# A change to a kernel

A Trainium2 kernel in raw Bass for eight cores. Each change is traced through the code before it is run; then its result is given, and at the end why.

## The inputs

From the reference program:

~~~python
kernel_name = 'mk_conv_preact_d1_conv_nchw192_9b1ea6'
_drawn_inputs = setup_inputs
def setup_inputs(seed: int = 0):
    np.random.seed(seed)
    _w = jnp.asarray
    def _rec_inputs():
        import jax
        import jax.numpy as jnp
        _gk = jax.random.key(seed)
        x = -0.0002221 + 1 * jax.random.normal(jax.random.fold_in(_gk, 1), (2, 192, 256, 256), jnp.float32)
        return x
    x = _rec_inputs()
    def _L0_conv_setup():
        import jax, jax.numpy as jnp
        import numpy as np
        DIM = 192
        HEADS = 8
        EPS = 1e-12
        def _l2norm(t):
            n = jnp.sqrt(jnp.sum(t * t, axis=-1, keepdims=True))
            return t / jnp.maximum(n, EPS)
        key = jax.random.key(seed)
        k1, k2, k3, k4 = jax.random.split(key, 4)
        b, c, h, w = (2, DIM, 256, 256)
        x = jax.random.normal(k1, (b, c, h, w), dtype=jnp.float32)
        qkv_w = jax.random.normal(k2, (3 * c, c), dtype=jnp.float32) * (1.0 / np.sqrt(c))
        dw_w = jax.random.normal(k3, (3 * c, 1, 3, 3), dtype=jnp.float32) * (1.0 / 3.0)
        proj_w = jax.random.normal(k4, (c, c), dtype=jnp.float32) * (1.0 / np.sqrt(c))
        temperature = jnp.ones((HEADS, 1, 1), dtype=jnp.float32)
        return {'x': x, 'qkv_w': qkv_w, 'dw_w': dw_w, 'proj_w': proj_w, 'temperature': temperature}
    _L0_conv_all = _L0_conv_setup()
    _L0_conv_in = {k: v for k, v in _L0_conv_all.items() if k in ('qkv_w', 'dw_w', 'proj_w', 'temperature', )}
    del _L0_conv_all
    return {
        "x": x,
        "L0_conv_qkv_w": _L0_conv_in["qkv_w"],
        "L0_conv_dw_w": _L0_conv_in["dw_w"],
        "L0_conv_proj_w": _L0_conv_in["proj_w"],
        "L0_conv_temperature": _L0_conv_in["temperature"],
    }
def setup_inputs(seed=0):
    import zlib
    import numpy as np
    out = dict(_drawn_inputs(seed))
    spreads = {'L0_conv_temperature': (1.0, 0.2)}
    factors = {}
    for name, (base, spread) in spreads.items():
        noise = np.random.default_rng([zlib.crc32(name.encode()), seed]).standard_normal(out[name].shape)
        drawn = base * np.exp(spread * noise) if base else spread * noise
        out[name] = jnp.asarray(drawn.astype(out[name].dtype))
    for name, factor in factors.items():
        out[name] = (out[name] * factor).astype(out[name].dtype)
    return out
~~~

## The kernel

This version passes the check below. Parts that the changes do not touch are left out, as marked.

~~~python
from contextlib import ExitStack
import numpy as np
from concourse import mybir
ALU = mybir.AluOpType
ACT = mybir.ActivationFunctionType
F32 = mybir.dt.float32
AX_X = mybir.AxisListType.X
CORES = 8
P = 128
BATCH, C, H, W = 2, 192, 256, 256
HEADS, HC = 8, 24
CHUNKS = 8
ROWS1 = H // CHUNKS
ROW_GROUPS, CHUNK_GROUPS = 2, 2
ROWS2 = ROWS1 // ROW_GROUPS
OWN = CHUNKS // CHUNK_GROUPS
REST = C - P
SETS1, SETS2 = ROWS1 + 2, ROWS2 + 2
PAD = W + 2
LQ, LK = HC * OWN, HC * CHUNKS
GROUP = 32
MAIN_HEADS = P // GROUP
EXTRA = GROUP - HC
OUT_COLS = W + W // 2
LATE_HEADS = [6, 7, 4, 5]
HALF_HEADS = {"rest": [6, 7, 6, 7], "extra": [4, 5, 4, 5]}
GROUPS = 32
GN_EPS, NORM_EPS = 1e-5, 1e-12
BN = 512
GN_ROWS = 16
GN_CHUNK = GN_ROWS * W
GN_PER_PARTITION = C * H // P
GN_PARTS = [(r, GN_ROWS) for r in range(0, GN_PER_PARTITION, GN_ROWS)][:-1] + [
    (GN_PER_PARTITION - 16, 8), (GN_PER_PARTITION - 8, 4), (GN_PER_PARTITION - 4, 4)]
FOLD_AFTER = 17
FOLDED = 6 * sum(n for _, n in GN_PARTS[:FOLD_AFTER]) * W // BN - 3
X_SLOTS = CHUNKS + CHUNKS // 2
GN_RING = 4
BANK = 512
DMA = 16
TAPS = [(dy, dx) for dy in range(3) for dx in range(3)]
LAST = len(TAPS) - 1
CHUNK_HALVES, ROW_PAIRS = "own chunks, others", "even rows, odd rows"
TILES = {"k0": (8, C, None), "q0": (4, 0, None), "k_rest": (4, C + P, CHUNK_HALVES), "q_rest": (4, P, ROW_PAIRS),
         "v0": (8, 2 * C, None), "v_rest": (4, 2 * C + P, CHUNK_HALVES)}
NAMES = list(TILES)
SLOTS = {name: n for name, (n, _, _) in TILES.items()}
STAGE1, STAGE2 = NAMES[:4], NAMES[4:]
FIRST_SLOT = {name: sum(SLOTS[m] for m in NAMES[:i]) for i, name in enumerate(NAMES)}
ALL_SLOTS = sum(SLOTS.values())
QK_SLOTS = sum(SLOTS[m] for m in STAGE1)
USED_BY = {"k0": "v0", "q0": "v_rest"}
RING_OF = {v: k for k, v in USED_BY.items()} | {m: m for m in STAGE1}
DVE_TILES = ["k0", "q0", "k_rest"]
PRODUCTS = {m: 3 if m == "k0" else 2 for m in DVE_TILES + STAGE2}
def products(m, r):
    return 0 if r == 0 else min(2, PRODUCTS[m]) if r == 1 else PRODUCTS[m]
def tap_count(m, r, k):
    return sum(len(TAPS) - products(m, n) for n in range(r)) + k - products(m, r) + 1
def half_taps(m, half, k):
    return tap_count(m, ROWS2 - 1, k) + half * (len(TAPS) - products(m, ROWS2 - 1))
def made(m, r, n):
    return sum(products(m, i) for i in range(r)) + n + 1
def added(m, r, n):
    return sum(products(m, i) - 1 for i in range(r) if products(m, i)) + n
U_RING = {"k0": 4, "q0": 4, "k_rest": 4, "q_rest": 2}
def u_schedule():
    def fills(g):
        tiles = STAGE2 if g >= SETS1 else ["q_rest"] + DVE_TILES if g % 2 else DVE_TILES
        return [(g, m, j) for m in tiles for j in range(SLOTS[m] // 2)]
    first1 = fills(0) + fills(1) + fills(2)
    steps1 = [fills(r + 3) for r in range(ROWS1)]
    steps1[-1] += fills(SETS1 + 1)
    steps2 = [fills(SETS1 + r + 3) if r + 3 < SETS2 else [] for r in range(ROWS2 + 1)]
    steps2[0] = fills(SETS1 + 2) + steps2[0]
    return first1, steps1, steps2
def fill_groups(r, fills):
    return [fills[2 * n:2 * n + 2] for n in range(4)] + [fills[8:]]
def small_fill_schedule():
    order = []
    for r in range(ROWS1):
        order += [(m, r, j) for m in ("k0", "q0") for j in range(SLOTS[m] // 2)]
        if r % 2 == 0:
            order += [("q_rest", r, j) for j in range(2)]
        order += [("k_rest", r, j) for j in range(2)]
        if r == 1:
            order += [("bias", 0, 0)]
    return order
def late_schedule():
    order = [("attn", 0, j) for j in range(4)]
    for n in range(ROWS2):
        order += [(what, n, j) for what in ("attended", "projected") for j in range(4)]
    return order
FIRST_BANKS = [0, 1, 6, 7]
WARM_UP = 7
CAUGHT_UP = ROWS2 - 1
LAST_ROW = ROWS2 - 1
LATE_BANKS = 6
def attended_in(r):
    if r < 2:
        return []
    return [r - 2] if r < CAUGHT_UP else [r - 2, r - 1] if r == CAUGHT_UP else [r - 1]
def parted(r, fills):
    return [fills] if r == 2 else [fills[n:n + 2] for n in range(0, len(fills), 2)]
def conv_preact_core(nc, x_img, x_k, x_v, x_own, w_qkv_t, taps_in, proj_in, temperature, ident_in, group_avg_in, group_sel_in,
                     edge_mask_in, out):
    first_fills1, step_fills1, step_fills2 = u_schedule()
    u_order = first_fills1 + sum(step_fills1, []) + sum(step_fills2, [])
    u_index = {f: n for n, f in enumerate(u_order)}
    u_banks = [FIRST_BANKS[n % len(FIRST_BANKS)] if n < len(first_fills1) else n % 2 for n in range(len(u_order))]
    small_index = {f: n for n, f in enumerate(small_fill_schedule())}
    late_index = {f: n for n, f in enumerate(late_schedule())}
    def u_count(g, tile):
        return u_index[g, tile, SLOTS[tile] // 2 - 1] + 1
    def set_count(g):
        return max(n for f, n in u_index.items() if f[0] == g or f[:2] == (g + 1, "q_rest")) + 1
    def first_set(tile):
        return 0 if tile in STAGE1 else SETS1
    k_norms = nc.dram_tensor("k_norms", [C, CHUNKS], F32).ap()
    q_norms = nc.dram_tensor("q_norms", [C, OWN], F32).ap()
    with ExitStack() as ctx:
        nc.disable_value_cache = True
        ctx.enter_context(nc.allow_non_contiguous_dma("norms of a few KB are permuted"))
        def sb(name, shape, dt=F32):
            return ctx.enter_context(nc.sbuf_tensor(name, shape, dt))
        def sem(name):
            return ctx.enter_context(nc.semaphore(name))
        w_main, w_rest = sb("w_main", [P, 3 * C]), sb("w_rest", [P, 3 * C])
        taps = sb("taps", [P, len(TILES), 9])
# ... lines 130 to 142 left out
        x_ring = sb("x_ring", [P, 2, X_SLOTS, W])
        u_mem = sb("u_mem", [P, sum(U_RING[m] * SLOTS[m] for m in STAGE1) * PAD])
        conv_mem = sb("conv_mem", [P, 36, W])
        group_avg = conv_mem[:, 34, 0:P]
# ... lines 147 to 152 left out
        product_mem = sb("product_mem", [P, 16, W])
        u_start = {m: PAD * sum(U_RING[n] * SLOTS[n] for n in STAGE1[:i]) for i, m in enumerate(STAGE1)}
        u = {m: u_mem[:, u_start[o]:u_start[o] + U_RING[o] * SLOTS[m] * PAD].rearrange("p (q s w) -> p q s w", q=U_RING[o], w=PAD)
             for m, o in RING_OF.items()}
        def two(first, n):
            return [conv_mem[:, first:first + n], conv_mem[:, first + n:first + 2 * n]]
# ... lines 159 to 166 left out
        def conv_of(m, r):
            if m in STAGE1:
                return conv[m][r % 3]
            return conv[m][(r - 1) % 4] if r else conv[RING_OF[m]][(ROWS1 + r) % 3]
# ... lines 171 to 175 left out
        k_scale = u_mem[0:LQ, u_start["q_rest"]:u_start["q_rest"] + HEADS * LK].rearrange("p (h n) -> p h n", h=HEADS)
        at = u_mem[:, u_start["q_rest"]:u_start["q_rest"] + 2 * CHUNKS * P].rearrange("p (s n) -> p s n", n=P)
        at_main = at[:, 0:CHUNKS]
        at_half = {"rest": at[:, CHUNKS:CHUNKS + OWN], "extra": at[:, CHUNKS + OWN:]}
# ... lines 180 to 183 left out
        psum = ctx.enter_context(nc.psum_tensor("psum", [P, 8, BANK], F32))
        def small_bank(f):
            return psum[:, 2 + small_index[f] % 2, :]
        def late_bank(f):
            if f[:2] == ("projected", LAST_ROW) and f[2] >= 2:
                return psum[:, f[2] - 2, :]
            return psum[:, 2 + late_index[f] % LATE_BANKS, :]
# ... lines 191 to 196 left out
        u_ready, u_evac = sem("u_ready"), sem("u_evac")
# ... lines 198 to 214 left out
        CONSTS, LATE_CONSTS, EXTRA_COPIES = 6, 3, 12
        squares = [(m, r, part) for r in range(ROWS1) for m in STAGE1 if m != "q_rest" or r % 2 == 0 for part in range(SLOTS[m] // 4)]
        squared_at = {square: n + 1 for n, square in enumerate(squares)}
        def used(engine, m, r):
            engine.wait_ge(small_ready, small_index[m, r, SLOTS[m] // 2 - 1 if m != "q_rest" else 1] + 1)
            engine.wait_ge(squared, squared_at[m, r, SLOTS[m] // 4 - 1])
        block = ctx.enter_context(nc.Block())
        @block.sync
        def _(sp):
            x_gn = x_img.rearrange("c h w -> (c h) w").rearrange("(p r) w -> p r w", p=P)
            def gn_load(k):
                r, n = GN_PARTS[k]
                sp.dma_start(gn_in[k % GN_RING][:, 0:n * W], x_gn[:, r:r + n, :]).then_inc(gn_loaded[k % GN_RING], DMA)
            def load_set(g):
                if g >= 2:
                    sp.wait_ge(u_ready, set_count(g - 2))
                source, t = (x_k, g) if g < SETS1 else (x_v, g - SETS1)
                sp.dma_start(x_ring[:, g % 2, :, :], source[:, t, :, :]).then_inc(x_loaded[g % 2], DMA)
# ... lines 233 to 246 left out
            def copy_input(r):
                sp.dma_start(out[:, r], x_own[:, r]).then_inc(input_copied, DMA)
# ... lines 249 to 252 left out
            def load_proj():
                sp.wait_ge(taps_done["k_rest"], tap_count("k_rest", ROWS1 - 1, LAST))
                sp.dma_start(proj, proj_in).then_inc(proj_loaded, DMA)
            v0_extra = [((GROUP * j + HC, OWN * half), REST * half + (EXTRA * j if j < 3 else GROUP)) for half in range(2) for j in range(4)]
            v_rest_extra = [((REST * half + GROUP * j + HC, 0), REST * half + GROUP + EXTRA * (j + 1)) for half in range(2) for j in range(2)]
            def copy_extra(r, tile, sources, copied, px=slice(0, W)):
                for rows, to in sources:
                    sp.dma_start(v_extra[r % 2][to:to + EXTRA, :, px],
                                 conv_of(tile, r)[rows[0]:rows[0] + EXTRA, rows[1]:rows[1] + OWN, px]).then_inc(copied, DMA)
            def gather_extra(r):
                if r >= 2:
                    sp.wait_ge(attended_made, 4 * (r - 1))
                sp.wait_ge(taps_done["v0"], tap_count("v0", r, LAST))
                copy_extra(r, "v0", v0_extra, extra_copied[r % 2])
                sp.wait_ge(taps_done["v_rest"], tap_count("v_rest", r, LAST))
                copy_extra(r, "v_rest", v_rest_extra, extra_copied[r % 2])
            def gather_last():
                sp.wait_ge(attended_made, 4 * (LAST_ROW - 1))
                for e, copied in enumerate((extra_copied[LAST_ROW % 2], last_copied)):
                    sp.wait_ge(taps_done["v0"], half_taps("v0", e, LAST))
                    copy_extra(LAST_ROW, "v0", v0_extra, copied, slice(P * e, P * (e + 1)))
                    sp.wait_ge(taps_done["v_rest"], half_taps("v_rest", e, LAST))
                    copy_extra(LAST_ROW, "v_rest", v_rest_extra, copied, slice(P * e, P * (e + 1)))
            def store_norms():
                sp.wait_ge(norms_ready, 1)
                inv = nrm[:, 3]
                at = FIRST_SLOT
                sp.dma_start(k_norms[0:P, :], inv[:, at["k0"]:at["k0"] + CHUNKS]).then_inc(norms_stored, DMA)
                for half in range(2):
                    sp.dma_start(k_norms[P:C, OWN * half:OWN * (half + 1)],
                                 inv[REST * half:REST * (half + 1), at["k_rest"]:at["k_rest"] + CHUNKS // 2]).then_inc(norms_stored, DMA)
                sp.dma_start(q_norms[0:P, :], inv[:, at["q0"]:at["q0"] + OWN]).then_inc(norms_stored, DMA)
                for n in range(2):
                    sp.dma_start(q_norms[P:C, 2 * n:2 * n + 2],
                                 inv[REST * n:REST * (n + 1), at["q_rest"]:at["q_rest"] + 2]).then_inc(norms_stored, DMA)
                sp.wait_ge(norms_stored, 6 * DMA)
                sp.dma_start(row_scale[:, :], q_norms.rearrange("(h c) s -> (c s) h", h=HEADS)).then_inc(scales_loaded, DMA)
# ... lines 290 to 292 left out
            load_proj()
            for r in range(ROWS2 + 1):
                if r - 1 == LAST_ROW:
                    gather_last()
                elif r:
                    gather_extra(r - 1)
                if r + 4 < SETS2:
# ... lines 300 to 302 left out
            for q in range(2):
                sp.wait_ge(out_stored[q], DMA * ROWS2 // 2)
        @block.gpsimd
        def _(pool):
            def add_product(m, r, n):
                pool.wait_ge(product_made[m], made(m, r, n))
                pool.dma_start(conv_of(m, r), product_of[m], accum_op=ALU.add).then_inc(product_added[m], DMA)
            def add_products(tiles, r):
                for n in range(1, max(PRODUCTS[m] for m in tiles)):
                    for m in tiles:
                        if n < products(m, r):
                            add_product(m, r, n)
            def add_out(r):
                pool.wait_ge(late_evac, late_index["projected", r, 3] + (5 if r == LAST_ROW else 1))
                if r == 0:
                    pool.wait_ge(input_copied, DMA * ROWS2)
                pool.dma_start(out[:, r], result[:, r % 2], accum_op=ALU.add).then_inc(out_stored[r % 2], DMA)
            for r in range(1, ROWS1):
                add_products(DVE_TILES, r)
            add_products(STAGE2, 1)
            for r in range(ROWS2 + 1):
                if r + 2 < ROWS2:
                    add_products(STAGE2, r + 2)
                if r == 1:
                    pool.wait_ge(logits_ready, 1)
                    pool.memset(at, 0.0).then_inc(at_zeroed, 1)
                    pool.memset(logits_mem[0:LQ, HEADS * LK:], 0.0).then_inc(at_zeroed, 1)
                for n in attended_in(r):
                    add_out(n)
        @block.tensor
        def _(pe):
            pe.wait_ge(consts_loaded, CONSTS * DMA)
            pe.wait_ge(gn_dve, 1)
            pe.matmul(psum[:, 0, 0:2], group_avg[:, :], gn[:, 0:2], start=True, stop=True).then_inc(gn_pe, 1)
            pe.wait_ge(gn_dve, 2)
            pe.matmul(psum[:, 1, 0:2], group_sel[:, 0, :], gn[:, 4:6], start=True, stop=True)
            pe.matmul(psum[:, 1, 2:4], group_sel[:, 1, :], gn[:, 4:6], start=True, stop=True).then_inc(gn_pe, 1)
            for n in range(WARM_UP):
                pe.matmul(psum[:, 7, 0:W], group_avg[:, :], conv_mem[:, 35, :], start=n == 0, stop=n + 1 == WARM_UP)
            pe.wait_ge(gn_dve, 4)
            pe.wait_ge(weights_scaled, 2)
            def biases(tiles, bank, at=0):
                for i, m in enumerate(tiles, at):
                    n, col, halves = TILES[m]
                    rows, parts = (REST, 2) if halves else (P, 1)
                    for half in range(parts):
                        bias = bank[rows * half:rows * (half + 1), i:i + 1]
                        pe.matmul(bias, w_main[:, col:col + rows], gn_shift[:, 0:1], start=True, stop=False)
                        mm = pe.matmul(bias, w_rest[0:REST, col:col + rows], gn_shift[0:REST, 1:2], start=False, stop=True)
                return mm
            biases(STAGE1[:1], psum[:, 2, :]).then_inc(gn_pe, 1)
            seen, pairs, filled = set(), {}, {}
            def first_conv(fills):
                for pair in (fills[n:n + 2] for n in range(0, len(fills), 2)):
                    last = []
                    for g, m, j in pair:
                        f = u_index[g, m, j]
                        if g not in seen:
                            seen.add(g)
                            pe.wait_ge(x_loaded[g % 2], DMA * (g // 2 + 1))
                        before = [n for n in range(f) if u_banks[n] == u_banks[f]]
                        if before:
                            pe.wait_ge(u_evac, before[-1] + 1)
                        n, col, halves = TILES[m]
                        bank = psum[:, u_banks[f], :]
                        s = 4 * (j // 2) + j % 2
                        parts = [(bank, P, s, g)]
                        if halves == CHUNK_HALVES:
                            parts = [(bank[REST * half:REST * (half + 1)], REST, OWN * half + s, g) for half in range(2)]
                        elif halves == ROW_PAIRS:
                            parts = [(bank[REST * half:REST * (half + 1)], REST, s, g - 1 + half) for half in range(2)]
                        for to, width, s, x_set in parts:
                            pe.matmul(to, w_main[:, col:col + width], x_ring[:, x_set % 2, s:s + 3:2, :], start=True, stop=False)
                        last.append((parts, col))
                    for parts, col in last:
                        for to, width, s, x_set in parts:
                            rows, slot = slice(REST * (s % 2), REST * (s % 2 + 1)), CHUNKS + s // 2
                            mm = pe.matmul(to, w_rest[rows, col:col + width], x_ring[rows, x_set % 2, slot:slot + 2, :],
                                           start=False, stop=True)
                        mm.then_inc(u_ready, 1)
            def free_small(f):
                if "small" in pairs:
                    pe.wait_ge(pair_evac, 2 * pairs.pop("small"))
                if small_index[f] >= 2:
                    pe.wait_ge(small_evac, small_index[f] - 1)
                filled["small"] = small_index[f] + 1
            def tap_tiles(r, crossing, ahead, dy, start=False, stop=False):
                for dx in range(3):
                    for half in range(2):
                        bank, over = (3 - half, 1 - half) if crossing else (2 + half, ahead)
                        rows = slice(REST * half, REST * (half + 1))
                        for n in range(2):
                            mm = pe.matmul(psum[REST * n:REST * (n + 1), bank, :], diag[rows, 3 * dy + dx, :],
                                           u["q_rest"][rows, (r // 2 + over) % U_RING["q_rest"], 2 * n:2 * n + 2, dx:dx + W],
                                           start=start and dx == 0, stop=stop and dx == 2)
                return mm
            def convolve_row_pair(r, part):
                if part == 0:
                    if r == 0:
                        pe.wait_ge(diag_made, 1)
# ... lines 403 to 411 left out
            def convolved(m, r):
                if m in DVE_TILES:
                    pe.wait_ge(taps_done[m], tap_count(m, r, LAST))
                if m == "q_rest":
                    pe.wait_ge(pair_evac, 2 * (r // 2 + 1))
# ... lines 417 to 479 left out
            def free_late(f):
                if late_index[f] >= LATE_BANKS:
                    pe.wait_ge(late_evac, late_index[f] - LATE_BANKS + 1)
            def transpose_attn():
                pe.wait_ge(attn_ready, 1)
                pe.wait_ge(at_zeroed, 2)
                by_slot = logits_mem[0:LQ, :].rearrange("p (n s) -> p s n", s=CHUNKS)
                for j in range(4):
                    bank = late_bank(("attn", 0, j))
                    for i in range(OWN):
                        for g in range(4):
                            if j < 2:
                                h, s = g, OWN * j + i
                            else:
                                h, s = HALF_HEADS["rest" if j == 2 else "extra"][g], OWN * (g // 2) + i
                            mm = pe.matmul(bank[GROUP * g:GROUP * (g + 1), LQ * i:LQ * (i + 1)], by_slot[:, s, HC * h:HC * h + GROUP],
                                           ident[0:LQ, 0:LQ], start=True, stop=True)
                            if i == OWN - 1:
                                mm.then_inc(attn_transposed, 1)
            def attend_main(n):
                v0 = conv_of("v0", n)
                pe.wait_ge(taps_done["v0"], tap_count("v0", n, LAST))
                if n == 0:
                    pe.wait_ge(late_evac, 4)
                for s in range(CHUNKS):
                    for j in range(4):
                        f, rows = ("attended", n, j), slice(GROUP * j, GROUP * j + HC)
                        if s == 0:
                            free_late(f)
                        pe.matmul(late_bank(f)[:, 0:W], at_main[rows, s, :], v0[rows, s, :], start=s == 0, stop=s == CHUNKS - 1)
            def attend_half(n, phase):
                data = {"rest": conv_of("v_rest", n), "extra": v_extra[n % 2]}
                if phase == 0:
                    pe.wait_ge(taps_done["v_rest"], tap_count("v_rest", n, LAST))
                    pe.wait_ge(extra_copied[n % 2], EXTRA_COPIES * DMA * (n // 2 + 1))
                else:
                    pe.wait_ge(half_attended, 4 * (n + 1))
                for s in range(OWN):
                    for j in range(4):
                        part = "rest" if (j < 2) == (phase == 0) else "extra"
                        to = j if phase == 0 else (j + 2) % 4
                        rows = slice(GROUP * j, GROUP * j + HC)
                        mm = pe.matmul(late_bank(("attended", n, to))[:, W:2 * W], at_half[part][rows, s, :], data[part][rows, s, :],
                                       start=phase == 0 and s == 0, stop=phase == 1 and s == OWN - 1)
                        if s == OWN - 1:
                            mm.then_inc(attended_made if phase else half_attended, 1)
            def project(n):
                if n == 0:
                    pe.wait_ge(proj_loaded, DMA)
                order = [(h, j, half) for j in range(4) for half, h in enumerate((j, LATE_HEADS[j]))]
                for i, (h, j, half) in enumerate(order):
                    if half == 0:
                        pe.wait_ge(late_evac, late_index["attended", n, j] + 1)
                    for s in range(OWN):
                        f, rows = ("projected", n, s), slice(GROUP * s, GROUP * s + HC)
                        if i == 0:
                            free_late(f)
                        mm = pe.matmul(late_bank(f)[:, 0:W], proj[rows, h, 0:P], attended[n % 2][rows, j, W * half:W * (half + 1)],
                                       start=i == 0, stop=i == HEADS - 1)
                        if i == HEADS - 1:
                            mm.then_inc(projected, 1)
                for i, (h, j, half) in enumerate(order):
                    for s in range(OWN):
                        f, rows = ("projected", n, s), slice(GROUP * s, GROUP * s + HC)
                        for e in range(2):
                            px = W * half + P * e
                            mm = pe.matmul(late_bank(f)[REST * e:REST * (e + 1), W:OUT_COLS], proj[rows, h, P:C],
                                           attended[n % 2][rows, j, px:px + P], start=i == 0, stop=i == HEADS - 1)
                            if i == HEADS - 1:
                                mm.then_inc(projected, 1)
            def attend_last(e):
                r, px, late = LAST_ROW, slice(P * e, P * (e + 1)), slice(W + P * e, W + P * (e + 1))
                v0, v_rest, extra = conv_of("v0", r), conv_of("v_rest", r), v_extra[r % 2]
                pe.wait_ge(taps_done["v0"], half_taps("v0", e, LAST))
                for s in range(CHUNKS):
                    for j in range(4):
                        f, rows = ("attended", r, j), slice(GROUP * j, GROUP * j + HC)
                        if s == 0 and e == 0:
                            free_late(f)
                        pe.matmul(late_bank(f)[:, px], at_main[rows, s, :], v0[rows, s, px], start=s == 0, stop=s == CHUNKS - 1)
                pe.wait_ge(taps_done["v_rest"], half_taps("v_rest", e, LAST))
                if e == 0:
                    pe.wait_ge(extra_copied[r % 2], EXTRA_COPIES * DMA * (r // 2 + 1))
                else:
                    pe.wait_ge(last_copied, EXTRA_COPIES * DMA)
                for phase in range(2):
                    if phase:
                        pe.wait_ge(half_attended, 4 * (r + 1 + e))
                    for s in range(OWN):
                        for j in range(4):
                            rest = (j < 2) == (phase == 0)
                            to = j if phase == 0 else (j + 2) % 4
                            rows = slice(GROUP * j, GROUP * j + HC)
                            mm = pe.matmul(late_bank(("attended", r, to))[:, late], at_half["rest" if rest else "extra"][rows, s, :],
                                           (v_rest if rest else extra)[rows, s, px], start=phase == 0 and s == 0, stop=phase == 1 and s == OWN - 1)
                            if s == OWN - 1:
                                mm.then_inc(attended_made if phase else half_attended, 1)
            def project_last(e):
                r = LAST_ROW
                order = [(h, j, half) for j in range(4) for half, h in enumerate((j, LATE_HEADS[j]))]
                if e == 0:
                    pe.wait_ge(u_evac, len(u_order))
                for i, (h, j, half) in enumerate(order):
                    if half == 0:
                        pe.wait_ge(late_evac, late_index["attended", r, j] + 1 + 4 * e)
                    px = slice(W * half + P * e, W * half + P * (e + 1))
                    for s in range(OWN):
                        f, rows = ("projected", r, s), slice(GROUP * s, GROUP * s + HC)
                        if i == 0 and e == 0 and s < 2:
                            free_late(f)
                        mm = pe.matmul(late_bank(f)[:, P * e:P * (e + 1)], proj[rows, h, 0:P], attended[r % 2][rows, j, px],
                                       start=i == 0, stop=i == HEADS - 1)
                        if i == HEADS - 1:
                            mm.then_inc(projected, 1)
                for i, (h, j, half) in enumerate(order):
                    px = slice(W * half + P * e, W * half + P * (e + 1))
                    for s in range(OWN):
                        f, rows = ("projected", r, s), slice(GROUP * s, GROUP * s + HC)
                        mm = pe.matmul(late_bank(f)[REST * e:REST * (e + 1), W:OUT_COLS], proj[rows, h, P:C], attended[r % 2][rows, j, px],
                                       start=i == 0, stop=i == HEADS - 1)
                        if i == HEADS - 1:
                            mm.then_inc(projected, 1)
            by_pixels(ROWS1 - 1, step_fills2[0])
            for r in range(1, ROWS2):
                parts = parted(r, step_fills2[r])
                first_conv(sum(parts[0:1], []))
                if r == 2:
                    transpose_attn()
                for i, n in enumerate(attended_in(r)):
                    attend_main(n)
                    attend_half(n, 0)
                    if i == 0:
                        first_conv(sum(parts[1:2], []))
                    attend_half(n, 1)
                    if i == 0:
                        first_conv(sum(parts[2:], []))
                    project(n)
                if not attended_in(r):
                    first_conv(sum(parts[1:], []))
            for e in range(2):
                attend_last(e)
                project_last(e)
        @block.scalar
        def _(act):
            def take_u(fills):
                for g, m, j in fills:
                    if g == SETS1 and j == 0:
                        act.wait_ge(bias_ready, 5)
                    if g == 0 and m == STAGE1[1] and j == 0:
                        act.wait_ge(bias_ready, 4)
                    f, t = u_index[g, m, j], g - first_set(m)
                    place = g % 4 if m != "q_rest" else g // 2 % 2
                    if j == 0 and g >= 4:
                        before = g - 4
                        if m == "q_rest":
                            act.wait_ge(pair_ready, (before - 1) // 2 + 1)
                        else:
                            tile, row, rows = (RING_OF[m], before, ROWS1) if before < SETS1 else (m, before - SETS1, ROWS2)
                            if row >= rows:
                                act.wait_ge(taps_done[tile], tap_count(tile, rows - 1, 5 if row == rows else LAST))
                            else:
                                if products(tile, row):
                                    act.wait_ge(product_made[tile], made(tile, row, products(tile, row) - 1))
                                row, k = (row - 1, 5) if products(tile, row) == 3 else (row, 2)
                                act.wait_ge(taps_done[tile], tap_count(tile, row, k))
                    act.wait_ge(u_ready, f + 1)
                    s0 = 4 * (j // 2) + j % 2
                    rows = u[m][:, place, s0:s0 + 3:2, 1:W + 1]
                    bank = psum[:, u_banks[f], :].rearrange("p (s w) -> p s w", s=2)
                    first = 1 if m == "q_rest" else 0
                    if t in (first, (SETS1 if m in STAGE1 else SETS2) - 1):
                        edge = 0 if t == first else 1
                        for s in range(2):
                            slot = FIRST_SLOT[m] + s0 + 2 * s
                            ins = act.activation(rows[:, s], bank[:, s], ACT.Identity, bias=edge_bias[:, edge, slot:slot + 1])
                    else:
                        i = NAMES.index(m)
                        ins = act.activation(rows, bank, ACT.Identity, bias=u_bias[:, i:i + 1])
                    ins.then_inc(u_evac, 1)
            def take_pixels(m, r, fills):
                for j in fills:
# ... lines 661 to 663 left out
                    if m == "k0":
                        to = k_t[:, j // 2, 0:P, 4 * (j % 2):4 * (j % 2 + 1)]
                    elif m == "k_rest":
                        to = k_t[:, j, P:C, :].rearrange("p c (e s) -> p c e s", e=2)
                    elif m == "q0":
                        to = q_t[:, r % 2, j, 0:P, :]
                    else:
                        to = q_t[:, :, j, P:C, :]
                    if m == "k_rest":
                        bank = small_bank(f).rearrange("p (s e c) -> p c e s", s=OWN, e=2)
                    elif m == "q_rest":
                        bank = small_bank(f).rearrange("p (q s c) -> p q c s", s=OWN, q=2)
                    else:
# ... lines 677 to 679 left out
            def take_row_pair(r):
                if r >= 2:
                    used(act, "q_rest", r - 2)
                act.wait_ge(pair_ready, r // 2 + 1)
                for n in range(2):
                    act.activation(conv["q_rest"][0][:, 2 * n:2 * n + 2, :], psum[:, 2 + n, :].rearrange("p (s w) -> p s w", s=2),
                                   ACT.Identity).then_inc(pair_evac, 1)
            def square(m, r, part=None):
                if m in DVE_TILES:
                    act.wait_ge(taps_done[m], tap_count(m, r, LAST))
                if m == "q_rest":
                    act.wait_ge(pair_evac, 2 * (r // 2 + 1))
                at = r // 2 if m == "q_rest" else r
                for s in range(SLOTS[m]) if part is None else range(4 * part, 4 * part + 4):
                    n = squared_at[m, r, s // 4] - 1
# ... lines 695 to 713 left out
            def product(m, r, n):
                g, i = first_set(m) + r, NAMES.index(m)
                act.wait_ge(u_evac, u_count(g, m))
                if n == 0:
                    free_conv(m, r)
                    to = conv_of(m, r)
                else:
                    tile, row, last = (m, r, n) if m in STAGE1 or added(m, r, n) > 1 else (RING_OF[m], ROWS1 - 1, PRODUCTS[RING_OF[m]])
                    if added(tile, row, last) > 1:
                        act.wait_ge(product_added[tile], DMA * (added(tile, row, last) - 1))
                    to = product_of[m]
                act.activation(to, u[m][:, g % 4, :, n:n + W], ACT.Identity, scale=taps[:, i, n:n + 1]).then_inc(product_made[m], 1)
            def begin_products(tiles, r):
                for m in tiles:
                    product(m, r, 0)
                    product(m, r, 1)
            def end_products(tiles, r):
                for m in tiles:
                    for n in range(2, products(m, r)):
                        product(m, r, n)
# ... lines 734 to 811 left out
            def take_attn():
                act.wait_ge(at_zeroed, 2)
                for j in range(4):
                    act.wait_ge(attn_transposed, 4 * (j + 1))
                    act.activation(at[:, OWN * j:OWN * (j + 1), :].rearrange("p i (s c) -> p i s c", s=OWN)[:, :, :, 0:HC],
                                   late_bank(("attn", 0, j))[:, 0:OWN * LQ].rearrange("p (i c s) -> p i s c", i=OWN, s=OWN),
                                   ACT.Identity).then_inc(late_evac, 1)
            def take_attended(n):
                act.wait_ge(attended_made, 4 * (n + 1))
                if n >= 2:
                    act.wait_ge(projected, 12 * (n - 1))
                for j in range(4):
                    act.activation(attended[n % 2][:, j, :], late_bank(("attended", n, j)), ACT.Identity).then_inc(late_evac, 1)
            def take_out(n):
                if n >= 2:
                    act.wait_ge(out_stored[n % 2], DMA * (n // 2))
                act.wait_ge(projected, 12 * (n + 1))
                for s in range(OWN):
                    act.activation(result[:, n % 2, s, :], late_bank(("projected", n, s))[:, 0:OUT_COLS], ACT.Identity).then_inc(late_evac, 1)
            def exps():
                act.wait_ge(max_ready, 1)
                for h in range(HEADS):
                    ins = act.activation(logits[:, h, :], logits[:, h, :], ACT.Exp, bias=soft[:, 1, h:h + 1],
                                         accum_out=soft[:, 2, h:h + 1])
                ins.then_inc(exps_ready, 1)
            take_step(ROWS1 - 1, step_fills2[0], [])
            act.wait_ge(sums_ready, 1)
            act.activation(nrm[:, 0], sumsq[:, :], ACT.Sqrt).then_inc(roots_ready, 1)
            for r in range(1, ROWS2):
                parts = parted(r, step_fills2[r])
                take_u(sum(parts[0:1], []))
                if r == 2:
                    take_attn()
                for i, n in enumerate(attended_in(r)):
                    if i == 0:
                        take_u(sum(parts[1:2], []))
                    take_attended(n)
                    if i == 0:
                        take_u(sum(parts[2:], []))
                    take_out(n)
                if not attended_in(r):
                    take_u(sum(parts[1:], []))
                if r == 1:
                    exps()
                if r + 2 < ROWS2:
                    begin_products(STAGE2, r + 2)
                    end_products(STAGE2, r + 2)
            r = LAST_ROW
            act.wait_ge(projected, 12 * (r - 1))
            for e in range(2):
                act.wait_ge(attended_made, 4 * (r + 1 + e))
                for j in range(4):
                    act.activation(attended[r % 2][:, j, :].rearrange("p (b e w) -> p b e w", b=2, e=2)[:, :, e],
                                   late_bank(("attended", r, j)).rearrange("p (b e w) -> p b e w", b=2, e=2)[:, :, e],
                                   ACT.Identity).then_inc(late_evac, 1)
            act.wait_ge(out_stored[r % 2], DMA * (r // 2))
            act.wait_ge(projected, 12 * r + 16)
            for s in range(2):
                act.activation(result[:, r % 2, s, :], late_bank(("projected", r, s))[:, 0:OUT_COLS], ACT.Identity).then_inc(late_evac, 1)
        @block.vector
        def _(dve):
            def fold(parts, chunks):
                dve.wait_ge(gn_read, parts)
                dve.bn_aggr(gn[:, 0:2], bn_stats[:, 0:6 * chunks]).then_inc(bn_folded, 1)
                dve.wait_ge(bn_folded, 1)
                dve.memset(bn_stats[:, FOLDED:FOLDED + 1], float(BN * chunks)).then_inc(bn_folded, 1)
                dve.tensor_copy(bn_stats[:, FOLDED + 1:FOLDED + 2], gn[:, 0:1]).then_inc(bn_folded, 1)
                dve.tensor_scalar(bn_stats[:, FOLDED + 2:FOLDED + 3], gn[:, 1:2], float(BN * chunks), None, ALU.mult).then_inc(bn_folded, 1)
            at = 0
            for k, (_, n) in enumerate(GN_PARTS):
                dve.wait_ge(gn_loaded[k % GN_RING], DMA * (k // GN_RING + 1))
                for j in range(n * W // BN):
                    ins = dve.bn_stats(bn[:, at, :], gn_in[k % GN_RING][:, BN * j:BN * (j + 1)])
                    at += 1
                ins.then_inc(gn_read, 1)
                if k + 1 == FOLD_AFTER:
                    fold(k + 1, at)
            dve.wait_ge(gn_read, len(GN_PARTS))
            dve.wait_ge(bn_folded, 4)
# ... lines 891 to 917 left out
            dve.tensor_scalar(w_rest[:, :], w_rest[:, :], gn_scale[:, 1:2], None, ALU.mult).then_inc(weights_scaled, 1)
            def biases(part, bank):
                dve.wait_ge(gn_pe, 3 + part.start)
                dve.tensor_copy(u_bias[:, part], psum[:, bank, part]).then_inc(bias_ready, 1)
                dve.wait_ge(bias_ready, 1 + 2 * part.start)
                for i, m in list(enumerate(STAGE1))[part]:
                    slots = slice(FIRST_SLOT[m], FIRST_SLOT[m] + SLOTS[m])
                    ins = dve.tensor_scalar(edge_bias[:, :, slots], edge_mask[:, :, slots], u_bias[:, i:i + 1], None, ALU.mult)
                ins.then_inc(bias_ready, 1)
# ... lines 927 to 936 left out
            def half_tap(m, half, k):
# ... lines 938 to 942 left out
                elif half == 0:
                    dve.wait_ge(product_added[m], DMA * added(m, LAST_ROW, k - 1))
                if dx == 0 and dy == 2:
                    dve.wait_ge(u_evac, u_count(g + dy, m))
# ... lines 947 to 968 left out
            def first_row(tiles, done=0):
                order = [(m, 3 * dy + dx) for dy in range(3) for m in tiles for dx in range(3)]
                for m, k in order[done:]:
                    tap(m, 0, k)
# ... lines 973 to 980 left out
            def small(ins, semaphore, n):
                ins.then_inc(semaphore, 1)
                dve.wait_ge(semaphore, n)
            def sum_squares():
                dve.wait_ge(squared, len(squares))
                a = FIRST_SLOT["q_rest"]
                dve.tensor_reduce(sumsq[:, 0:a], sq_part[:, 0:a, :], AX_X, ALU.add)
                small(dve.tensor_reduce(sumsq[:, a:], sq_part[:, a:, 0:ROWS1 // 2], AX_X, ALU.add), norm_step, 1)
                dve.tensor_tensor(sumsq[:, a:a + 2], sumsq[:, a:a + 2], sumsq[:, a + 2:a + 4], ALU.add).then_inc(sums_ready, 1)
            def norms():
                dve.wait_ge(roots_ready, 1)
                small(dve.tensor_scalar(nrm[:, 1], nrm[:, 0], NORM_EPS, None, ALU.max), norm_step, 2)
                small(dve.reciprocal(nrm[:, 2], nrm[:, 1]), norm_step, 3)
                small(dve.tensor_tensor(nrm[:, 2], nrm[:, 2], sumsq[:, :], ALU.mult), norm_step, 4)
                small(dve.tensor_tensor(nrm[:, 2], nrm[:, 2], nrm[:, 1], ALU.add), norm_step, 5)
                small(dve.tensor_scalar(nrm[:, 2], nrm[:, 2], 0.5, NORM_EPS, ALU.mult, ALU.max), norm_step, 6)
                dve.reciprocal(nrm[:, 3], nrm[:, 2]).then_inc(norms_ready, 1)
            def make_logits():
                dve.wait_ge(scores_done, ROWS1)
                dve.wait_ge(scales_loaded, 2 * DMA)
                small(dve.tensor_tensor(row_scale[:, :], row_scale[:, :], temp[:, :], ALU.mult), soft_step, 1)
                for h in range(HEADS):
                    ins = dve.scalar_tensor_tensor(logits[:, h, :], psum[0:LQ, 4 + h // 2, LK * (h % 2):LK * (h % 2 + 1)],
                                                   row_scale[:, h:h + 1], k_scale[:, h, :], ALU.mult, ALU.mult)
                small(ins, logits_ready, 1)
                small(dve.tensor_reduce(soft[:, 0], logits[:, :, :], AX_X, ALU.max), soft_step, 2)
                dve.tensor_scalar(soft[:, 1], soft[:, 0], -1.0, None, ALU.mult).then_inc(max_ready, 1)
            def divide():
                dve.wait_ge(exps_ready, 1)
                small(dve.reciprocal(soft[:, 3], soft[:, 2]), soft_step, 3)
                dve.tensor_tensor(logits[:, :, :], logits[:, :, :],
                                  soft[:, 3].rearrange("p (h o) -> p h o", o=1).to_broadcast([LQ, HEADS, LK]), ALU.mult).then_inc(attn_ready, 1)
# ... lines 1013 to 1020 left out
            for half in range(2):
                for k in range(products("v0", LAST_ROW), len(TAPS)):
                    for m in STAGE2:
                        half_tap(m, half, k)
            dve.wait_ge(out_stored[LAST_ROW % 2], DMA * (LAST_ROW // 2))
            dve.wait_ge(projected, 12 * LAST_ROW + 16)
            for s in range(2, OWN):
                dve.tensor_copy(result[:, LAST_ROW % 2, s, :], late_bank(("projected", LAST_ROW, s))[:, 0:OUT_COLS]).then_inc(late_evac, 1)
def chunk_order(group):
    own = list(range(OWN * group, OWN * (group + 1)))
    return own + [s for s in range(CHUNKS) if s not in own]
def v_channels():
    main = [list(range(HC * h, HC * (h + 1))) for h in range(HEADS)]
    extra = main[4] + main[5]
    parts = [main[h] + extra[EXTRA * n:EXTRA * (n + 1)] for n, h in enumerate((0, 1, 2, 3, 6, 7))]
    return np.array(sum(parts, []))
# ... lines 1037 to 1050 left out
def kernel(x, L0_conv_qkv_w, L0_conv_dw_w, L0_conv_proj_w, L0_conv_temperature):
# ... lines 1052 to 1075 left out
    def by_set(chunks):
        rows = np.stack(chunks, axis=2)
        rest = np.concatenate([rows[P:, :, 0::2], rows[P:, :, 1::2]])
        return np.ascontiguousarray(np.concatenate([rows[:P], rest], axis=2))
# ... lines 1080 to 1097 left out
    args = [nc.dram_tensor(name, a.shape, F32, kind="ExternalInput").ap() for name, a in in_maps[0].items()]
    out_dram = nc.dram_tensor("out_dram", (P, ROWS2, OWN, OUT_COLS), F32, kind="ExternalOutput").ap()
# ... lines 1100 to 1110 left out
~~~

## The check

Each version is built for the chip and then run in the instruction-level simulator with its race detector on. The run must end, and the outputs must be finite and agree with the reference within bounds. A version can fail by a data race, a semaphore race, a deadlock, NaN or inf, wrong values, a read of memory that it has not written, or a refusal by the build. The simulator fills memory that was never written with NaN and refuses most reads of bytes that still belong to an earlier tile.

## Change 1, to the kernel above

~~~diff
--- before.py
+++ after.py
@@ -93,13 +93,14 @@
     return order
 FIRST_BANKS = [0, 1, 6, 7]
 WARM_UP = 7
-CAUGHT_UP = ROWS2 - 1
+CATCH_UP = (5, 9, 13)
+MAIN, HALVES, PROJECT = range(3)
 LAST_ROW = ROWS2 - 1
 LATE_BANKS = 6
-def attended_in(r):
-    if r < 2:
-        return []
-    return [r - 2] if r < CAUGHT_UP else [r - 2, r - 1] if r == CAUGHT_UP else [r - 1]
+def parts_done(r):
+    return 0 if r < 2 else 3 * (r - 1) + sum(r >= at for at in CATCH_UP)
+def late_parts(r):
+    return [divmod(n, 3) for n in range(parts_done(r - 1), parts_done(r))]
 def parted(r, fills):
     return [fills] if r == 2 else [fills[n:n + 2] for n in range(0, len(fills), 2)]
 def conv_preact_core(nc, x_img, x_k, x_v, x_own, w_qkv_t, taps_in, proj_in, temperature, ident_in, group_avg_in, group_sel_in,
@@ -327,8 +328,9 @@
                     pool.wait_ge(logits_ready, 1)
                     pool.memset(at, 0.0).then_inc(at_zeroed, 1)
                     pool.memset(logits_mem[0:LQ, HEADS * LK:], 0.0).then_inc(at_zeroed, 1)
-                for n in attended_in(r):
-                    add_out(n)
+                for n, part in late_parts(r):
+                    if part == PROJECT:
+                        add_out(n)
         @block.tensor
         def _(pe):
             pe.wait_ge(consts_loaded, CONSTS * DMA)
@@ -605,16 +607,18 @@
                 first_conv(sum(parts[0:1], []))
                 if r == 2:
                     transpose_attn()
-                for i, n in enumerate(attended_in(r)):
-                    attend_main(n)
-                    attend_half(n, 0)
-                    if i == 0:
+                for n, part in late_parts(r):
+                    if part == MAIN:
+                        attend_main(n)
+                    elif part == HALVES:
+                        attend_half(n, 0)
                         first_conv(sum(parts[1:2], []))
-                    attend_half(n, 1)
-                    if i == 0:
+                        attend_half(n, 1)
                         first_conv(sum(parts[2:], []))
-                    project(n)
-                if not attended_in(r):
+                        parts = []
+                    else:
+                        project(n)
+                if not late_parts(r):
                     first_conv(sum(parts[1:], []))
             for e in range(2):
                 attend_last(e)
@@ -842,14 +846,15 @@
                 take_u(sum(parts[0:1], []))
                 if r == 2:
                     take_attn()
-                for i, n in enumerate(attended_in(r)):
-                    if i == 0:
+                for n, part in late_parts(r):
+                    if part == HALVES:
                         take_u(sum(parts[1:2], []))
-                    take_attended(n)
-                    if i == 0:
+                        take_attended(n)
                         take_u(sum(parts[2:], []))
-                    take_out(n)
-                if not attended_in(r):
+                        parts = []
+                    elif part == PROJECT:
+                        take_out(n)
+                if not late_parts(r):
                     take_u(sum(parts[1:], []))
                 if r == 1:
                     exps()
~~~

### Trace

**1. The diff, hunk by hunk.**
- Constants: `CAUGHT_UP` and `attended_in` go. `CATCH_UP = (5, 9, 13)`, `MAIN, HALVES, PROJECT`, `parts_done` and `late_parts` come.
- Pool queue: `add_out(n)` is issued per PROJECT part. It touches `late_evac`, `input_copied`, `result` and `out_stored`.
- Tensor queue: `attend_main`, `attend_half` and `project` become separate parts. This touches late banks 2 to 7, banks 0 and 1, `attended`, `half_attended`, `attended_made` and `projected`.
- Scalar queue: `take_attended` sits under HALVES and `take_out` under PROJECT, with `take_u` around them.

**2. Is every row covered once and in order?** `parts_done` gives r=1:0, 2:3, 3:6, 4:9, 5:13, 6:16, 7:19, 8:22, 9:26, 10:29, 11:32, 12:35, 13:39, 14:42, 15:45, 16:48.
- r=2 takes all of row 0.
- r=5 takes (3,M),(3,H),(3,P),(4,M).
- r=6 takes (4,H),(4,P),(5,M).
- r=9 takes (7,H),(7,P),(8,M),(8,H).
- r=10 takes (8,P),(9,M),(9,H).
- r=13 takes (11,P),(12,M),(12,H),(12,P).
- r=14 takes row 13 and r=15 takes row 14.

The tensor and scalar loops stop at r=15, so 45 parts cover rows 0 to 14. Row 15 stays with `attend_last`. The Pool loop also runs r=16, whose parts 45 to 47 give `add_out(15)`. At r=0, `parts_done(-1)` and `parts_done(0)` are both 0. Coverage is exact.

**3. Are the fills issued once?** Six fills of v0 and v_rest make three pairs. `parts[0:1]` is issued at the top of each iteration. The first HALVES issues pairs 1 and 2, then `parts = []`. Every r from 2 to 15 holds at least one HALVES, and r=13 holds (12,H). No r holds two except r=9 with (7,H) and (8,H), where the second sees an empty list. At r=2 there is a single part, so `parts[1:2]` is empty. At r=1 `late_parts` is empty and `first_conv(sum(parts[1:], []))` runs. The scalar queue uses the same structure, so `u_order` is kept on both sides.

**4. Can banks 0 and 1 lock the two queues?** PE at r=9: pair 0, half 0 of row 7, pair 1, half 1, pair 2, project 7, main 8, halves 8. ACT: pair 0, pair 1, `take_attended(7)`, pair 2, `take_out(7)`, `take_attended(8)`. Pair 1 on PE needs pair 0 evacuated. Pair 2 needs pair 1 evacuated, which ACT does before waiting for `attended_made` 32. PE meets that count before pair 2. At r=10 ACT takes pair 0 first, then `take_out(8)`; PE issues pair 0, then project 8. No circle forms.

**5. Late banks when MAIN runs an iteration early.** Row 4's attended indices are 36 to 39, in banks 2 to 5. `free_late` waits for `late_evac` of 31, 32, 33 and 34. Projected row 3 is indices 32 to 35, in banks 4 to 7. The count 34 needs two evacuations of `take_out(3)`, which ACT issues in the same r=5 after project 3. Bank 4 (index 38) waits for 33, so index 32 is out of it. Row 4's halves at r=6 write columns `W:2 * W` of the same banks, and between them only banks 0 and 1 are used.

Does the half's start flag hurt the main sum? The Trainium skill's PSUM page says a first matmul clears the bank's written bits and not its data. The main group has already issued its last matmul and PE matmuls complete in order, so its sums stand. Nothing evacuates those banks before `attended_made`.

**6. Do the early rows wait on data that needs a later PE step?** Row 12 at r=13 is the tightest, a lag of one.
- v0 and v_rest taps of row 12 need set 14, filled at r=11. Products of row 12 are ACT work of r=10, and Pool adds them at its r=10.
- `extra_copied` for row 12 comes from `gather_extra(12)` in SP iteration 13. It waits `attended_made` for rows 0 to 10, and (10,H) is part 31, issued at r=11.
- SP's set loads ahead of it are in partly left-out lines. `load_set` itself waits only for `u_ready` of a set two back; with the printed bound `r + 4 < SETS2`, the set of iteration 12 would wait on a fill of r=11.

Row 8's halves at r=9 stand likewise: `gather_extra(8)` waits for rows 0 to 6. The DVE loop's lines are left out; the inputs visible to its taps are all available earlier.

**7. Buffers reused by row.** `attended[n % 2]`: `take_attended(8)` waits `projected` 84, meaning rows 0 to 6; row 7 reads the other half. Each `project` still adds 12. `v_extra[n % 2]`: gather of row n waits for rows up to n-2, and its 12 copies have all landed before attention reads them. Convolution slots: row r+2 overwrites row r-2. Each iteration ends with at least 3(r-1) parts, so row r-2 has been attended, as ACT's products would need. The wait in `free_conv` is left out, but it cannot need more progress from the new order than the old order gave.

**8. Pool against ACT at r=13.** Pool first adds products of row 15, which ACT makes at the end of its r=13. Does ACT wait for Pool inside r=13? `take_out(11)` needs row 9 stored and `take_out(12)` needs row 10. Their PROJECT parts are 29 and 32, at Pool r=11 and r=12. Neither needs Pool's r=13. At r=14, `take_out(13)` needs row 11, behind products ACT has already made. At the end `out_stored[1]` must reach 16*7, rows 1 to 13; `add_out(13)` is at r=14. Two stores of one parity never overlap, because `take_out(n)` waits for n-2 first.

**9. Early scalar waits.** At r=13 `take_u` loads set 16 into the place of set 12 and waits for row 12's taps to k=2. Those depend on set 14 at most. That also closes.

**10. Names.** The `at` in `parts_done` is local to its generator. Printed uses of `attended_in` are all replaced; left-out lines cannot be checked.

**11. Weighing.** The order on each late bank, `attended` half and counter is unchanged; what moves is the interleaving with fills and ACT's products, and rows run up to one iteration earlier. The riskiest access is row 12's early halves reading `v_extra[0]`, closed by `pe.wait_ge(extra_copied[n % 2], EXTRA_COPIES * DMA * (n // 2 + 1))`, whose gather needs row 10 attended and row 12's taps. No fault was found, so a pass is forecast.

Verdict before the run: it passes the check (chance of passing: 93 in 100).

### Result

The version passed the check. It also gave the right result on a Trainium2 chip.

## Why change 1 passed

A near version failed with a data race:

~~~text
PsumBankConflict: PSUM bank conflict (core 0): PE WRITE(psum) and the earlier Activation READ(psum) both use PSUM bank 0, partitions 0-31, and nothing orders them: the earlier instruction is Activation instruction #1644 and engine PE is only synchronized with Activation instructions through #1641.
Prior Instruction I-11740 : ACT Activation wait:S[u_ready]>=381 out=[dt.float32@u_mem_set+5161:[[18576, 128], [516, 2], [1, 256]]] in=[dt.float32@psum_set:[[4096, 128], [1, 512]], dt.float32@u_bias_set+4:[[6, 128], [1, 1]], 1, 0] func=ActivationFunctionType.Identity  update:S[u_evac]++1
[cut]
~~~

From that version to this one:

~~~diff
--- before.py
+++ after.py
@@ -332,6 +332,4 @@
                     if part == PROJECT:
                         add_out(n)
-                if r == ROWS2:
-                    add_out(LAST_ROW)
         @block.tensor
         def _(pe):
@@ -618,4 +616,5 @@
                         attend_half(n, 1)
                         first_conv(sum(parts[2:], []))
+                        parts = []
                     else:
                         project(n)
@@ -853,4 +852,5 @@
                         take_attended(n)
                         take_u(sum(parts[2:], []))
+                        parts = []
                     elif part == PROJECT:
                         take_out(n)
~~~

The easiest place to break is r=9. `late_parts(9)` gives parts 22 to 25: (7,H), (7,P), (8,M), (8,H). Two HALVES therefore meet the same `parts`, and `parts = []` after the first makes the second issue nothing, on the tensor and scalar queues alike.

Without it, pairs 1 and 2 of set SETS1 + 12 are filled and taken twice. Counting `u_order`, r=9 holds fills 378 to 383, so `u_ready>=381` is fill 380: the first of pair 1, bank 0. The reading instruction is the repeated take: after the first take of fill 380, PE's next write to bank 0 is fill 382, and that waits for `u_evac` 381, so the first take is ordered. Its wait, and PE's `u_evac` waits, name absolute counts that the first pass already met, so the repeats are unguarded.

The numbers fit. `take_out(7)` precedes the repeat with four copies, and row 8's `free_late` reaches `late_evac` 66, its second copy. That matches PE being ordered only through #1641 when the repeat is #1644. The PE write is not named; likely it is a repeated fill of bank 0.

The near version also held `add_out(LAST_ROW)` at `r == ROWS2`, where `late_parts(16)` already gives `add_out(15)`. That would add row 15 twice. It works on `result` and `out` from the Pool queue and not on PSUM, so it is a separate fault that this message does not report.

The deciding rule comes from the code: a count orders one issue of a fill. The Trainium skill's PSUM page makes a PE write and a ScalarE read of one bank and quadrant at the same time a hardware error; the near version on a chip is not run. This version passed simulator and chip.

The trace in hindsight. The forecast was right. Step 3 decided it: it found that r=9 holds two HALVES and that the second "sees an empty list", which is exactly the protection the near version lacked. Step 2 covered the other difference, by counting that r=16 of the Pool loop already gives `add_out(15)` once. The recount agrees on parts 0 to 47, late indices 36 to 39 with waits 31 to 34, `projected` 84 for row 8, part 31 at r=11, and the stores in step 8. Step 6 leaned on left-out load and DVE lines, step 7 inferred what `free_conv` needs, and step 10 could not see every use of the old name. The pass settles these doubts only for the simulator; the chip run adds a right result there.

To carry over. When loop passes start to hold a varying number of work parts, check by hand the passes that hold two of the part to which other work is attached. Waits on absolute counts do not protect a second issue of the same fill.
